# A change to a kernel

A Trainium2 kernel in raw Bass. Each change is traced through the code before it is run; then its result is given, and at the end why.

## The inputs

From the reference program:

~~~python
kernel_name = 'mk_decoder_postln_d1_seqx_r8_0cf0f8'
~~~

The reference program's inputs, by name, type and shape:

~~~text
x: float32 [4, 256, 256]
ctx_2048: float32 [4, 256, 256]
mask_Bx1xS2_ff0: float32 [4, 1, 256]
L0_attn_Wqkv: float32 [768, 256]
L0_attn_b_qkv: float32 [768]
L0_attn_Wout: float32 [256, 256]
L0_attn_b_out: float32 [256]
L0_ffn_w_fc: float32 [640, 256]
L0_ffn_w_proj: float32 [256, 640]
~~~

## The kernel

This version passes the check below. Parts that the changes do not touch are left out, as marked.

~~~python
from contextlib import ExitStack
import numpy as np
import concourse.bass as bass
from concourse import mybir
F32 = mybir.dt.float32
BF16 = mybir.dt.bfloat16
FP16 = mybir.dt.float16
I32 = mybir.dt.int32
ALU = mybir.AluOpType
ACT = mybir.ActivationFunctionType
AX = mybir.AxisListType
P = 128
B, S, D, H = 4, 256, 256, 16
HD = D // H
T = B * S
TB = T // P
DC = D // P
F = 640
FC = F // P
HALF = T // 2
HC = P // HD
# ... lines 22 to 24 left out
ROW_BIAS = HD * len(PRODUCTS)
ROW_MAX = ROW_BIAS + 3
ROWS = ROW_MAX + 3
TRI = P + 2 * P
MASKED = -1.0e9
LN_EPS = 1e-5
FP8_MAX = 448.0
FP8_EPS = 1e-12
EXPONENT = 0x7F800000
FP8_SMALLEST = 2.0 ** -6
H_SCALE = 0.25
BANK_SM, BANK_ST, BANK_O, BANK_Y = 0, 4, 6, 7
# ... lines 37 to 44 stand in the diff
                   alibi, out):
    es = ExitStack()
    with es:
        def sb(name, shape, dt=F32):
            return es.enter_context(nc.sbuf_tensor(name, shape, dt))
        def sem(name):
            return es.enter_context(nc.semaphore(name))
        xT = sb("xT", [P, DC, T])
        x_res = sb("x_res", [P, TB, D])
        wqk = sb("wqk", [P, DC, 4, P])
        bqk = sb("bqk", [P, 4])
        wv = sb("wv", [P, DC, D])
        bv = sb("bv", [P, D])
        bo = sb("bo", [P, D])
        wo = sb("wo", [P, DC, D])
        wfc = sb("wfc", [P, DC, F])
        wpj = sb("wpj", [P, FC, D])
        wfc_t = sb("wfc_t", [P, DC, F], FP16)
        wpj_t = sb("wpj_t", [P, FC, D], FP16)
        w_low = sb("w_low", [P, FC * D], FP16)
        kv_ctx = sb("kv_ctx", [P, TB, D])
        kv_q = sb("kv_q", [P, TB, D], BF16)
        maskb = sb("maskb", [P, B, D])
        ones_b = sb("ones_b", [3, T], BF16)
        ident = sb("ident", [P, P], BF16)
        ident_f = sb("ident_f", [P, P])
        mask_qk = sb("mask_qk", [P, 2, P], BF16)
        mask_kq = sb("mask_kq", [P, 2, P], BF16)
        qk_t = sb("qk_t", [P, 2, HALF])
        qk_r = sb("qk_r", [P, 2, HALF])
        parts = sb("parts", [P, 3, 2, B, DC * S], BF16)
        stack_q = sb("stack_q", [P, B * H * S], BF16)
# ... lines 77 to 81 left out
        negm_p = sb("negm_p", [P, 2, 2, P // HC, HC], BF16)
        negm_T = sb("negm_T", [3 * HC, 2, S], BF16)
# ... lines 84 to 88 left out
        r1 = x_res
# ... lines 90 to 97 left out
        sc = sb("sc", [P, 32])
        qe = sb("qe", [P, 2, 2 * D])
# ... lines 100 to 106 left out
        h_hi = over(stack_k, 0, [P, FC, T], FP16)
        h_lo = over(stack_k, FC * T, [P, FC, T], FP16)
        x_qT = over(stack_k, 2 * FC * T, [P, DC, T], BF16)
        x2_hi = over(stack_k, (2 * FC + DC) * T, [P, DC, T], FP16)
        x2_lo = over(stack_k, (2 * FC + 2 * DC) * T, [P, DC, T], FP16)
        x2 = over(parts, 0, [P, TB, D], F32)
        x1m = over(parts, 2 * TB * D, [P, TB, D], F32)
        y_out = over(parts, 4 * TB * D, [P, TB, D], F32)
        x1 = over(stack_q, 0, [P, TB, D], F32)
        x_q = over(stack_q, 2 * TB * D, [P, TB, D], BF16)
        hu, hs = qk_t, qk_r
        magic = xT[:].rearrange("p c (a n) -> p (c a) n", n=D)
# ... lines 119 to 125 stand in the diff
        bq_done = sem("bq_done")
        qk_mm, qk_f32, qk_p0, qk_r1, qk_p1, qk_p2 = (sem(n) for n in (
            "qk_mm", "qk_f32", "qk_p0", "qk_r1", "qk_p1", "qk_p2"))
        stacked = [sem(f"stacked_{b}") for b in range(B)]
        stack_ready = sem("stack_ready")
        stack_const = sem("stack_const")
        v_mm, v_done, vb_done = sem("v_mm"), sem("v_done"), sem("vb_done")
        smax_mm, smax_red, mparts, mT_mm, mT_done, mrows = (sem(n) for n in (
            "smax_mm", "smax_red", "mparts", "mT_mm", "mT_done", "mrows"))
        st_mm, exp_done, pv_mm, o_copied = (sem(n) for n in (
            "st_mm", "exp_done", "pv_mm", "o_copied"))
        ot_mm, rden_done, o_done, oT_mm, oT_done, y_mm, r1_done = (sem(n) for n in (
            "ot_mm", "rden_done", "o_done", "oT_mm", "oT_done", "y_mm", "r1_done"))
        stat_done, aggr_done = sem("stat_done"), sem("aggr_done")
        ve_done, pow_done, rstd_done = sem("ve_done"), sem("pow_done"), sem("rstd_done")
        x1_done, x1m_done = sem("x1_done"), sem("x1m_done")
# ... lines 142 to 151 stand in the diff
        f1_mm, hu_done, hs_done, hhi_done, hlo_done, f2_mm, r3_done, y_done = (sem(n) for n in (
            "f1_mm", "hu_done", "hs_done", "hhi_done", "hlo_done", "f2_mm", "r3_done", "y_done"))
        stored = sem("stored")
        def wait(eng, s, value):
            if isinstance(value, int) and value <= 0:
# ... lines 157 to 165 left out
        def cols(b, i, first, count):
            at = (b * H + i) * S + first
            return slice(at, at + count) if isinstance(b, int) else bass.ds(at, count)
# ... lines 169 to 172 left out
        def diag(bank):
            return ps[:, bank, :].rearrange("p (a c) -> p a c", c=2 * P)[:, :, 0:P]
        units = [(half, j) for half in range(2) for j in range(4)]
        def unit_part(n, i):
            half, j = units[n]
            return parts[:, i, j // 2, 2 * half:2 * half + 2, (j % 2) * S:(j % 2 + 1) * S]
        def head(i):
            return HC * (i % 2) + i // 2
        blk_ctx = es.enter_context(nc.Block())
# ... lines 182 to 199 stand in the diff
                sp.wait_ge(stacked[b], 12 * 16)
                sp.nop().then_inc(stack_ready, 1)
            out_v = out.rearrange("b (c p) n -> p (b c) n", p=P)
            for n in range(B - 1):
                sp.wait_ge(y_done, 2 * n + 2)
                sp.dma_start(out_v[:, 2 * n:2 * n + 2, :], y_out[:, 2 * n:2 * n + 2, :]).then_inc(stored, 16)
            for k in range(TB - 2, TB):
                sp.wait_ge(y_done, k + 1)
                sp.dma_start(out_v[:, k:k + 1, :], y_out[:, k:k + 1, :]).then_inc(stored, 16)
            sp.wait_ge(stored, 16 * (B + 1))
        @blk_ctx.gpsimd
        def _(pool):
# ... lines 212 to 216 left out
            nc.gpsimd.memset(negm_p[:], 0.0).then_inc(zeros, 1)
# ... lines 218 to 220 left out
            nc.gpsimd.memset(mask_qk[:], 0.0)
            nc.gpsimd.memset(mask_kq[:], 0.0)
            step(nc.gpsimd.memset(ident_f[:], 0.0))
            nc.gpsimd.affine_select(out=mask_qk[:], in_=mask_qk[:], compare_op=ALU.is_ge, fill=MASKED,
# ... lines 225 to 229 left out
            nc.gpsimd.tensor_copy(ident[:], ident_f[:]).then_inc(consts, 1)
# ... lines 231 to 233 left out
            pool.dma_start(stack_k[ROW_BIAS:ROW_BIAS + 3, :].rearrange("p (b n) -> p b n", b=B),
                           alibi.unsqueeze(1).to_broadcast([3, B, H * S])).then_inc(stack_const, 16)
            def third_part(n):
                pool.wait_ge(qk_p1, n + 1)
                nc.gpsimd.tensor_tensor(out=unit_part(n, 2), in0=qk_r[:, n % 2, :].rearrange("p (b t) -> p b t", b=2),
                                        in1=unit_part(n, 1), op=ALU.subtract).then_inc(qk_p2, 1)
# ... lines 240 to 244 left out
            def rstds(n, of=(0, 1)):
                first, last = of[0], of[-1]
                wait_apart(pool, aggr_done, 2 * n + last + 1)
                later = isinstance(n, int) and n >= B
                side = n % 2 if later else 0
                if later and n >= B + 2 and first == 0:
                    u = n - 2 - B
                    pool.wait_ge(x2_done if u < B else y_done, 2 * (u % B) + 2)
                nc.gpsimd.tensor_scalar(ve[:, side, first:last + 1], mv[:, side, first:last + 1, 1], LN_EPS, None,
                                        ALU.add).then_inc(ve_done, 1)
                if later:
                    nc.gpsimd.tensor_scalar(nmean[:, side, first:last + 1], mv[:, side, first:last + 1, 0], -1.0,
                                            None, ALU.mult)
                before = n + (1 if len(of) == 1 and first == 1 else 0)
                pool.wait_ge(ve_done, before + 1)
                nc.gpsimd.tensor_tensor(out=rstd[:, side, first:last + 1], in0=ve[:, side, first:last + 1],
                                        in1=expo[:, first:last + 1], op=ALU.pow)\
                    .then_inc(pow_done if later else rstd_done, 1)
                if later:
                    pool.wait_ge(pow_done, before - B + 1)
                    nc.gpsimd.tensor_tensor(out=nbias[:, side, first:last + 1], in0=nmean[:, side, first:last + 1],
                                            in1=rstd[:, side, first:last + 1], op=ALU.mult).then_inc(rstd_done, 1)
            def add_mask(b):
                pool.wait_ge(x1_done, 2 * b + 2)
                nc.gpsimd.tensor_tensor(out=x1m[:, 2 * b:2 * b + 2, :], in0=x1[:, 2 * b:2 * b + 2, :],
# ... lines 270 to 273 left out
            pool.wait_ge(ld["x"], 16)
            pool.wait_ge(ld["bo"], 16)
            nc.gpsimd.tensor_tensor(out=x_res[:], in0=x_res[:],
                                    in1=bo[:].unsqueeze(1).to_broadcast([P, TB, D]),
                                    op=ALU.add).then_inc(xres_done, 1)
            pool.wait_ge(wsum, 2)
            step(nc.gpsimd.partition_all_reduce(sc[:, 4:6], sc[:, 2:4], P, bass.bass_isa.ReduceOp.add))
            step(nc.gpsimd.tensor_scalar(sc[:, 14:16], sc[:, 4:6], 1.0 / (D * F), 1e-5, ALU.mult, ALU.max))
            nc.gpsimd.tensor_scalar(sc[:, 16:18], sc[:, 14:16], 0.7, None, ALU.mult)
            nc.gpsimd.tensor_scalar(sc[:, 18:20], sc[:, 14:16], -0.7, None, ALU.mult)
            step(nc.gpsimd.tensor_tensor(out=sc[:, 22:23], in0=sc[:, 14:15], in1=sc[:, 14:15], op=ALU.mult))
            step(nc.gpsimd.tensor_tensor(out=sc[:, 23:24], in0=sc[:, 22:23], in1=sc[:, 15:16], op=ALU.mult))
            nc.gpsimd.tensor_scalar(sc[:, 24:25], sc[:, 23:24], H_SCALE ** -2, None, ALU.mult)\
                .then_inc(tern_done, 1)
            def round_context(n):
# ... lines 289 to 291 left out
                nc.gpsimd.tensor_tensor(out=kv_q[:, 2 * n:2 * n + 2, :], in0=k2, in1=m2, op=ALU.subtract)\
                    .then_inc(kvq_done, 1)
            def body(b, prev, nxt):
                if not prev:
                    round_context(0)
                    round_context(1)
# ... lines 298 to 304 stand in the diff
                if prev:
                    rstds(b - 1)
            body(0, False, True)
            with pool.Fori(1, B - 1) as b:
                body(b, True, True)
            body(B - 1, True, False)
            add_mask(B - 2)
            rstds(B - 1)
# ... lines 313 to 320 stand in the diff
                pool.wait_ge(hs_done, n + 1)
                nc.gpsimd.tensor_scalar(h_hi[:, hc, half * HALF:(half + 1) * HALF], hs[:, n % 2, :], 1.0, 0.0,
                                        ALU.mult, ALU.add).then_inc(hhi_done, 1)
            for n in range(2 * FC):
                hidden_high(n)
            for n in range(2 * B, 3 * B - 1):
                rstds(n)
            rstds(3 * B - 1, (0,))
            rstds(3 * B - 1, (1,))
        @blk_ctx.scalar
        def _(act):
            act.dma_start(bqk[:], b_qk).then_inc(ld["bqk"], 16)
# ... lines 333 to 340 stand in the diff
                act.wait_ge(qk_mm, n + 1)
                wait(act, qk_r1, n - 1)
                nc.scalar.activation(qk_t[:, n % 2, :], ps[:, 4 + n % 4, :], ACT.Identity, bias=bqk[:, j:j + 1],
                                     scale=HD ** -0.5 if j < 2 else 1.0).then_inc(qk_f32, 1)
# ... lines 345 to 362 stand in the diff
            act.wait_ge(wsum, 1)
            sum_weights(wpj, 3)
            def exps(b, p):
                for i in (2 * p, 2 * p + 1):
# ... lines 367 to 369 left out
                    nc.scalar.activation(pT[:, i % P_SLOTS, :], ps[:, BANK_ST + i % 2, 0:TRI], ACT.Exp)\
                        .then_inc(exp_done, 1)
            def copy_o(b, i):
                act.wait_ge(pv_mm, b * GROUPS + 2 * i + 2)
                wait(act, ot_mm, b * 2)
                nc.scalar.activation(o_raw[:, 2 * i:2 * i + 2, :].rearrange("p g q -> p (g q)"),
                                     ps[:, BANK_O, :], ACT.Copy).then_inc(o_copied, 1)
            def copy_oT(b):
                act.wait_ge(oT_mm, b + 1)
# ... lines 379 to 388 stand in the diff
                                     v_nat[:, blocks(b), :].rearrange("p k (h d) -> p k h d", h=H), ACT.Copy)\
                    .then_inc(vb_done, 1)
            def body(b, prev, nxt):
                for p in range(PAIRS):
# ... lines 393 to 395 left out
                    if p == 2:
                        send_max(b, 1)
                        copy_values(b)
                    if p == 4 and prev:
                        copy_oT(b - 1)
                    if p == 5:
# ... lines 402 to 408 stand in the diff
            body(0, False, True)
            with act.Fori(1, B - 1) as b:
                body(b, True, True)
            body(B - 1, True, False)
            copy_o(B - 1, 1)
            act.wait_ge(y_mm, B - 1)
            for i in range(2):
                act.wait_ge(oT_mm, B + i)
                nc.scalar.activation(oT[:, :, i * P:(i + 1) * P],
                                     ps[:, BANK_SM + 2 + i, 0:D].rearrange("p (c q) -> p c q", c=DC), ACT.Copy)\
                    .then_inc(oT_done, 1)
            def turned(n):
                act.wait_ge(xqT_mm, n + 1)
                nc.scalar.activation(x_qT[:, :, n * S:(n + 1) * S],
                                     ps[:, n % 2, 0:S].bitcast(BF16).rearrange("p (c t) -> p c t", c=DC),
                                     ACT.Copy).then_inc(xqT_done, 1)
# ... lines 425 to 430 left out
            def x2_high(n):
                act.wait_ge(x2T_mm, n + 1)
                nc.scalar.activation(x2_hi[:, :, n * S:(n + 1) * S],
                                     ps[:, 4 + n % 2, :].rearrange("p (c t) -> p c t", c=DC), ACT.Copy)\
                    .then_inc(x2hi_done, 1)
            def hidden(n):
                act.wait_ge(f1_mm, n + 1)
                nc.scalar.activation(hu[:, n % 2, :], ps[:, F1_BANKS[n % 4], :], ACT.Relu, scale=H_SCALE)\
                    .then_inc(hu_done, 1)
                act.wait_ge(hu_done, n + 1)
                wait(act, hlo_done, n - 1)
                nc.scalar.activation(hs[:, n % 2, :], hu[:, n % 2, :], ACT.Square).then_inc(hs_done, 1)
            for n in range(B + 2):
                if n >= 2:
                    norm(x2, n - 2, B + n - 2, x2_done)
                    if n == B + 1:
                        hidden(1)
# ... lines 448 to 450 left out
                if n == B:
                    hidden(0)
            for n in range(2, 2 * FC):
                hidden(n)
# ... lines 455 to 457 left out
        def _(dve):
# ... lines 459 to 464 left out
            dve.wait_ge(ld["bqk"], 16)
            v.tensor_scalar(bqk[:, 0:2], bqk[:, 0:2], HD ** -0.5, None, ALU.mult).then_inc(bq_done, 1)
            def qk_parts(n):
                wait(dve, qk_p2, n - 1)
# ... lines 469 to 476 stand in the diff
                    dve.wait_ge(ld["bv"], 16)
                v.tensor_tensor(out=v_nat[:, 2 * n:2 * n + 2, :],
                                in0=ps[:, n, :].rearrange("p (k n) -> p k n", k=2),
                                in1=bv[:].unsqueeze(1).to_broadcast([P, 2, D]), op=ALU.add)\
                    .then_inc(v_done, 1)
            def fp8_scale(amax, scale, inverse, done):
                step(v.tensor_scalar(sc[:, 20:21], amax, FP8_EPS, None, ALU.max))
                step(v.reciprocal(sc[:, 21:22], sc[:, 20:21]))
                v.tensor_scalar(scale, sc[:, 21:22], FP8_MAX, None, ALU.mult).then_inc(done, 1)
                v.tensor_scalar(inverse, sc[:, 20:21], 1.0 / FP8_MAX, None, ALU.mult).then_inc(done, 1)
            def rounding(dst, y):
                step(v.tensor_scalar(dst.bitcast(I32), y.bitcast(I32), EXPONENT, None, ALU.bitwise_and))
                return v.tensor_scalar(dst, dst, FP8_SMALLEST, 1.5 * 2.0 ** 20, ALU.max, ALU.mult)
            for n in range(4):
                qk_parts(n)
            dve.wait_ge(ld["ctx"], 16)
            v.tensor_reduce(sc[:, 0:1], kv_ctx[:].rearrange("p a n -> p (a n)"), AX.X, ALU.max,
# ... lines 494 to 497 left out
            fp8_scale(sc[:, 1:2], sc[:, 8:9], sc[:, 9:10], ctx_scaled)
            def row_max(b, p):
# ... lines 500 to 504 left out
                bank = BANK_SM + 2 * (p % 2)
# ... lines 506 to 508 left out
            def max_parts(b, half):
                done = 6 * (2 * b + half)
                dve.wait_ge(smax_red, b * PAIRS + 4 * half + 4)
                wait(dve, mT_mm, 2 * b + half - 1)
                if isinstance(b, int) and b == 0 and half == 0:
                    dve.wait_ge(zeros, 1)
# ... lines 515 to 530 left out
            def copy_max(b, half):
                dve.wait_ge(mT_mm, 2 * b + half + 1)
                wait(dve, mrows, 16 * (2 * b + half - 1))
                v.tensor_copy(negm_T[:, half, :], ps[0:3 * HC, MT_BANK[half], TRI:512].bitcast(BF16))\
                    .then_inc(mT_done, 1)
            def normalise(b, i, bank):
# ... lines 537 to 541 left out
                for c in range(DC):
                    last = v.tensor_tensor(out=o_nrm[:, i, c * P:(c + 1) * P].rearrange("p (h d) -> p h d", d=HD),
# ... lines 544 to 546 left out
                last.then_inc(o_done, 1)
            def add_residual(b):
                dve.wait_ge(y_mm, b + 1)
                v.tensor_tensor(out=r1[:, blocks(b), :], in0=ps[:, BANK_Y, :].rearrange("p (k n) -> p k n", k=2),
                                in1=x_res[:, blocks(b), :], op=ALU.add).then_inc(r1_done, 1)
# ... lines 552 to 562 left out
            def statistics(rows, n, parity, summed, count):
                wait_apart(dve, summed, count)
# ... lines 565 to 567 left out
            def first_norm(b):
                dve.wait_ge(rstd_done, b + 1)
                for i in range(2):
                    v.tensor_scalar(x1[:, block(b, i), :], r1[:, block(b, i), :], mv[:, 0, i, 0:1],
                                    rstd[:, 0, i:i + 1], ALU.subtract, ALU.mult).then_inc(x1_done, 1)
                dve.wait_ge(x1_done, 2 * b + 2)
                v.tensor_reduce(amax[:, b:b + 1] if isinstance(b, int) else amax[:, bass.ds(b, 1)],
                                x1[:, blocks(b), :], AX.XY, ALU.max, apply_absolute_value=True).then_inc(b_max, 1)
            def ternarise(i):
                w2, wt2 = ((wfc, wfc_t), (wpj, wpj_t))[i]
                w2, wt2 = w2[:].rearrange("p a n -> p (a n)"), wt2[:].rearrange("p a n -> p (a n)")
                dve.wait_ge(tern_done, 1 + i)
                step(v.tensor_scalar(w_low[:], w2, sc[:, 18 + i:19 + i], None, ALU.is_lt))
                v.scalar_tensor_tensor(wt2, w2, sc[:, 16 + i:17 + i], w_low[:], ALU.is_gt, ALU.subtract)\
                    .then_inc(tern_done, 1)
            def context_magic(n):
                dve.wait_ge(kv_scaled, n + 1)
                k2 = kv_ctx[:, 2 * n:2 * n + 2, :]
                step(v.tensor_scalar(k2, k2, FP8_MAX, -FP8_MAX, ALU.min, ALU.max))
                rounding(magic[:, 2 * n:2 * n + 2, :], kv_ctx[:, 2 * n:2 * n + 2, :]).then_inc(kv_magic, 1)
            def body(b, prev, nxt):
                for p in range(PAIRS):
                    if prev and p == 2:
                        normalise(b - 1, 0, BANK_Y)
                        normalise(b - 1, 1, BANK_O)
                    if nxt:
# ... lines 594 to 596 left out
                    if nxt and p == 3:
                        max_parts(b + 1, 0)
                    if nxt and p == 4:
                        copy_max(b + 1, 0)
                    if nxt and p == 7:
                        max_parts(b + 1, 1)
                    if prev and p == 5:
                        add_residual(b - 1)
                    if prev and p == 7:
# ... lines 606 to 613 stand in the diff
                row_max(0, p)
                if p == 3:
# ... lines 616 to 623 stand in the diff
            with dve.Fori(1, B - 1) as b:
                body(b, True, True)
            body(B - 1, True, False)
            normalise(B - 1, 0, BANK_SM)
            normalise(B - 1, 1, BANK_SM + 1)
            for i in range(2):
                k = 2 * (B - 1) + i
                dve.wait_ge(y_mm, B + i)
                v.tensor_tensor(out=r1[:, k, :], in0=ps[:, BANK_ST + i, 0:D], in1=x_res[:, k, :], op=ALU.add)\
# ... lines 633 to 637 left out
            dve.wait_ge(b_max, B)
            v.tensor_reduce(sc[:, 10:11], amax[:], AX.X, ALU.max).then_inc(x_max, 1)
            dve.wait_ge(x_all, 1)
            fp8_scale(sc[:, 11:12], sc[:, 12:13], sc[:, 13:14], xs_done)
            dve.wait_ge(xs_done, 1)
            def unit(a, n):
# ... lines 644 to 651 stand in the diff
                    wait(dve, xq_done, n - 1)
                    v.tensor_scalar(m.bitcast(I32), y.bitcast(I32), EXPONENT, None, ALU.bitwise_and)\
                        .then_inc(q_step, 1)
                elif k == 2:
                    v.tensor_scalar(m, m, FP8_SMALLEST, 1.5 * 2.0 ** 20, ALU.max, ALU.mult).then_inc(q_step, 1)
                elif k == 3:
                    v.scalar_tensor_tensor(y, y, -FP8_MAX, m, ALU.max, ALU.add).then_inc(q_step, 1)
                else:
                    v.tensor_tensor(out=unit(x_q, n), in0=y, in1=m, op=ALU.subtract).then_inc(xq_done, 1)
            def cross_residual(n, k):
                if k == 0:
                    dve.wait_ge(xa_mm, n + 1)
                    dve.wait_ge(x1m_done, n + 1)
                    v.scalar_tensor_tensor(unit(r1, n), ps[:, 2 + n % 2, :], sc[:, 25:26], unit(x1m, n),
                                           ALU.mult, ALU.add).then_inc(r2_done, 1)
                elif k == 1:
                    dve.wait_ge(r2_done, n + 1)
                    sums_of_block(lambda i: r1[:, 2 * n + i, :], B + n, 0)
                elif k == 2:
# ... lines 671 to 673 left out
            def x2_low(n):
                dve.wait_ge(x2hi_done, n + 1)
                v.tensor_tensor(out=x2_lo[:, :, n * S:(n + 1) * S],
                                in0=ps[:, 4 + n % 2, :].rearrange("p (c t) -> p c t", c=DC),
                                in1=x2_hi[:, :, n * S:(n + 1) * S], op=ALU.subtract).then_inc(x2lo_done, 1)
            def hidden(n):
                half, hc = divmod(n, FC)
                dve.wait_ge(hhi_done, n + 1)
                v.tensor_tensor(out=h_lo[:, hc, half * HALF:(half + 1) * HALF], in0=hs[:, n % 2, :],
                                in1=h_hi[:, hc, half * HALF:(half + 1) * HALF], op=ALU.subtract)\
                    .then_inc(hlo_done, 1)
            def last_residual(n):
                dve.wait_ge(f2_mm, n + 1)
                v.scalar_tensor_tensor(unit(r1, n), ps[:, 2 + n, :], sc[:, 24:25], unit(x2, n),
                                       ALU.mult, ALU.add).then_inc(r3_done, 1)
                statistics(lambda i: r1[:, 2 * n + i, :], 2 * B + n, (2 * B + n) % 2, r3_done, n + 1)
            for n in range(B + 2):
# ... lines 691 to 694 left out
                        cross_residual(n - 1, 0)
                if 1 <= n < B + 1:
                    for k in range(1, 4):
                        cross_residual(n - 1, k)
                if n == 0:
# ... lines 700 to 714 stand in the diff
                dve.wait_ge(f2_mm, B + i)
                v.scalar_tensor_tensor(r1[:, 2 * n + i, :], ps[:, LAST_BANKS[i], i * D:(i + 1) * D], sc[:, 24:25],
                                       x2[:, 2 * n + i, :], ALU.mult, ALU.add).then_inc(r3_done, 1)
                dve.wait_ge(r3_done, B + i)
                sums_of_block(lambda i: r1[:, 2 * n + i, :], 3 * B - 1, i)
                aggregate(3 * B - 1, (3 * B - 1) % 2, (i,))
        @blk_ctx.tensor
        def _(pe):
# ... lines 723 to 740 stand in the diff
            pe.wait_ge(ld["xT1"], 16)
            for n in range(TB // 2):
                for i in range(2):
                    k = 2 * n + i
                    for c in range(DC):
                        last = mm(ps[:, n, i * D:(i + 1) * D], xT[:, c, k * P:(k + 1) * P], wv[:, c, :],
                                  start=(c == 0), stop=(c == DC - 1))
                last.then_inc(v_mm, 1)
            def score_max(b, p):
                wait(pe, smax_red, b * PAIRS + p - 1)
                if p == 6:
                    pe.wait_ge(mT_done, 2 * b + 1)
                if p == 3:
                    wait(pe, mT_done, 2 * b)
                for e in range(2):
                    i, bank = 2 * p + e, BANK_SM + 2 * (p % 2) + e
                    mm(diag(bank), ident[:], mask_qk[:], start=True, stop=False, skip_group_check=True)
                    mm(ps[:, bank, 0:P], stack_q[0:ROW_MAX, cols(b, i, 0, P)], stack_k[0:ROW_MAX, cols(b, i, 0, P)],
                       start=False, stop=False, skip_group_check=True)
                    last = mm(ps[:, bank, P:TRI], stack_q[0:ROW_MAX, cols(b, i, P, P)],
                              stack_k[0:ROW_MAX, cols(b, i, 0, S)], start=False, stop=True, skip_group_check=True)
                last.then_inc(smax_mm, 1)
            def scores(b, p):
                if p % 4 == 0:
                    pe.wait_ge(mrows, 16 * (2 * b + p // 4 + 1))
                for i in (2 * p, 2 * p + 1):
                    wait(pe, exp_done, b * H + i - 1)
                    bank = BANK_ST + i % 2
                    mm(diag(bank), ident[:], mask_kq[:], start=True, stop=False, skip_group_check=True)
                    mm(ps[:, bank, 0:S], stack_k[0:ROWS, cols(b, i, 0, P)], stack_q[0:ROWS, cols(b, i, 0, S)],
                       start=False, stop=False, skip_group_check=True)
                    mm(ps[:, bank, S:TRI], stack_k[0:ROWS, cols(b, i, P, P)], stack_q[0:ROWS, cols(b, i, P, P)],
                       start=False, stop=True, skip_group_check=True).then_inc(st_mm, 1)
            def max_to_rows(b, half):
                pe.wait_ge(mparts, 6 * (2 * b + half + 1))
                spare = ps[:, MT_BANK[half], TRI:512]
                for i in range(2):
                    last = nc.tensor.transpose(spare[:, i * P // 2:(i + 1) * P // 2].bitcast(BF16),
                                               negm_p[:, half, i, :, :].rearrange("p a h -> p (a h)"), ident[:])
                last.then_inc(mT_mm, 1)
            def values(b, g):
# ... lines 782 to 788 stand in the diff
                o = (g % 2) * S
                for k in range(2):
                    for j in range(4):
                        prob = pT[:, (4 * g + j) % P_SLOTS, :]
                        last = mm(ps[32 * j:32 * j + 32, BANK_O, o + k * P:o + S],
                                  v_ones[:, k, head(4 * g + j), :],
                                  prob[:, 0:S] if k == 0 else prob[:, S:TRI], start=(k == 0), stop=(k == 1),
                                  skip_group_check=True)
                last.then_inc(pv_mm, 1)
            def queries_down(b, i, bank):
                if i == 0:
                    pe.wait_ge(o_copied, 2 * b + 2)
                if isinstance(b, int) and b == B - 1 and i == 0:
                    pe.wait_ge(mT_done, 2 * B)
                for g in range(GROUPS):
                    last = nc.tensor.transpose(ps[:, bank, g * P:(g + 1) * P],
                                               o_raw[:, g, i * P:(i + 1) * P], ident_f[:])
                last.then_inc(ot_mm, 1)
            def features_down(b):
                pe.wait_ge(o_done, 2 * b + 2)
                for i in range(2):
                    for c in range(DC):
                        last = nc.tensor.transpose(ps[:, BANK_Y, c * S + i * P:c * S + (i + 1) * P],
                                                   o_nrm[:, i, c * P:(c + 1) * P], ident_f[:])
                last.then_inc(oT_mm, 1)
            def project(b):
                pe.wait_ge(oT_done, b + 1)
                for i in range(2):
                    for c in range(DC):
                        last = mm(ps[:, BANK_Y, i * D:(i + 1) * D], oT[:, c, i * P:(i + 1) * P], wo[:, c, :],
                                  start=(c == 0), stop=(c == DC - 1))
                last.then_inc(y_mm, 1)
            def body(b, prev, nxt):
                for p in range(PAIRS):
                    scores(b, p)
                    if p == 0 and prev and nxt:
# ... lines 825 to 827 left out
                    if nxt:
# ... lines 829 to 833 left out
                    if p == 4 and nxt:
                        max_to_rows(b + 1, 0)
                    if p == 0 and prev:
                        values(b - 1, 3)
                    if p == 1 and prev:
                        queries_down(b - 1, 0, BANK_Y)
                        queries_down(b - 1, 1, BANK_O)
# ... lines 841 to 858 stand in the diff
            with pe.Fori(1, B - 1) as b:
                body(b, True, True)
            body(B - 1, True, False)
            values(B - 1, 3)
            queries_down(B - 1, 0, BANK_SM)
            queries_down(B - 1, 1, BANK_SM + 1)
            for i in range(2):
                pe.wait_ge(o_done, 2 * (B - 1) + i + 1)
                for c in range(DC):
                    last = nc.tensor.transpose(ps[:, BANK_SM + 2 + i, c * P:(c + 1) * P],
                                               o_nrm[:, i, c * P:(c + 1) * P], ident_f[:])
                last.then_inc(oT_mm, 1)
            for i in range(2):
                pe.wait_ge(oT_done, B + i)
                for c in range(DC):
                    last = mm(ps[:, BANK_ST + i, 0:D], oT[:, c, i * P:(i + 1) * P], wo[:, c, :],
                              start=(c == 0), stop=(c == DC - 1))
                last.then_inc(y_mm, 1)
            pe.wait_ge(kvq_done, 4)
            pe.wait_ge(r1_done, B + 1)
            def turn_values(n):
                pe.wait_ge(xq_done, n + 1)
                wait(pe, xqT_done, n - 1)
                tr = ps[:, n % 2, 0:S].bitcast(BF16)
                for i in range(2):
                    for c in range(DC):
                        last = nc.tensor.transpose(tr[:, c * S + i * P:c * S + (i + 1) * P],
                                                   x_q[:, 2 * n + i, c * P:(c + 1) * P], ident[:])
                last.then_inc(xqT_mm, 1)
            def cross(n):
                pe.wait_ge(xqT_done, n + 1)
                wait(pe, r2_done, n - 1)
                for i in range(2):
                    k = 2 * n + i
                    for c in range(DC):
                        last = mm(ps[:, 2 + n % 2, i * D:(i + 1) * D], x_qT[:, c, k * P:(k + 1) * P],
                                  kv_q[:, 2 * n + c, :], start=(c == 0), stop=(c == DC - 1))
                last.then_inc(xa_mm, 1)
            def turn_x2(n):
                pe.wait_ge(x2_done, 2 * n + 2)
                wait(pe, x2lo_done, n - 1)
                for i in range(2):
                    for c in range(DC):
                        last = nc.tensor.transpose(ps[:, 4 + n % 2, c * S + i * P:c * S + (i + 1) * P],
                                                   x2[:, 2 * n + i, c * P:(c + 1) * P], ident_f[:])
                last.then_inc(x2T_mm, 1)
            def hidden(n):
                half, hc = divmod(n, FC)
                if hc == 0:
                    pe.wait_ge(x2lo_done, 2 * half + 2)
                wait(pe, hu_done, n - 3)
                for c in range(DC):
                    for part in (x2_hi, x2_lo):
                        last = mm(ps[:, F1_BANKS[n % 4], :], wfc_t[:, c, hc * P:(hc + 1) * P],
                                  part[:, c, half * HALF:(half + 1) * HALF],
                                  start=(c == 0 and part is x2_hi), stop=(c == DC - 1 and part is x2_lo))
                last.then_inc(f1_mm, 1)
            def back(n):
# ... lines 917 to 943 stand in the diff
                        hidden(m)
            pe.wait_ge(r2_done, 4)
            for n in range(EARLY, 2 * FC):
                hidden(n)
            for n in range(B):
                back(n)
def kernel(x, ctx_2048, mask_Bx1xS2_ff0, L0_attn_Wqkv, L0_attn_b_qkv, L0_attn_Wout, L0_attn_b_out,
# ... lines 951 to 955 left out
    x, ctx, mask, wqkv, bqkv, wout, bout, wfc, wproj = (_np.asarray(a) for a in (
        x, ctx_2048, mask_Bx1xS2_ff0, L0_attn_Wqkv, L0_attn_b_qkv, L0_attn_Wout, L0_attn_b_out,
        L0_ffn_w_fc, L0_ffn_w_proj))
    w_qk = wqkv[:2 * D].reshape(4, HC, HD, D).transpose(3, 0, 2, 1).reshape(D, 4 * P)
    b_qk = bqkv[:2 * D].reshape(4, HC, HD).transpose(2, 1, 0).reshape(P, 4)
    slopes = 1.0 / 2.0 ** (_np.arange(1, H + 1, dtype=_np.float32) * _np.float32(8.0 / H))
    alibi = _np.arange(1 - S, 1, dtype=_np.float32)[None, :] * slopes.astype(_np.float32)[:, None]
    alibi = alibi.reshape(DC, HC, S).transpose(1, 0, 2).reshape(H * S)
    alibi_parts = _np.zeros((3, H * S), dtype=_mybir.dt.np(BF16))
    for part in range(3):
        alibi_parts[part] = alibi
        alibi = alibi - alibi_parts[part].astype(_np.float32)
    arrays = {
        "x_nat": x, "x_tr": x.reshape(T, D).T, "ctx_in": ctx, "mask_in": mask, "w_qk": w_qk, "b_qk": b_qk,
        "w_v": wqkv[2 * D:].T, "b_v": bqkv[2 * D:], "w_out": wout.T, "b_out": bout,
        "w_fc": wfc.T, "w_proj": wproj.T, "alibi": alibi_parts,
# ... lines 972 to 980 left out
~~~

## The check

Each version is built for the chip and then run in the instruction-level simulator with its race detector on. The run must end, and the outputs must be finite and agree with the reference within bounds. A version can fail by a data race, a semaphore race, a deadlock, NaN or inf, wrong values, a read of memory that it has not written, or a refusal by the build. The simulator fills memory that was never written with NaN and refuses most reads of bytes that still belong to an earlier tile. The race detector takes semaphore waits and drains, with what follows from them, as order. Queue order serves between TensorE's matmuls and transposes, except in the row-tile case below; on another engine it does not order a compute instruction's write after an earlier compute instruction's read, whatever the distance. It also counts as data races, when nothing orders them, two engines on one PSUM bank and 32-partition quadrant, reads included; two matmuls from different row tiles of one tiling mode into one bank and quadrant; and two Pool instructions in which different Q7 cores both read or both write the same 16 partitions, the cores being counted from each operand's start partition. A wait on an engine's compute instruction covers its earlier compute instructions. Most reads of SBUF or PSUM bytes last written under another tensor's name are refused, padding included.

## Change 1, to the kernel above

~~~diff
--- before.py
+++ after.py
@@ -37,8 +37,13 @@
 MT_BANK = (1, 3)
 F1_BANKS = (6, 7, 0, 1)
 LAST_BANKS = (5, 0)
-WARM = (34, 5, 2)
-WARM_UP = 20
+WARM_START = 20
+WARM_MAXIMA = 4
+WARM_SCALE = 68
+WARM_TURNED = 4
+WARM_UNIT = 10
+MAGIC_PAIRS = (2, 3)
+RESIDUAL_AT = 3
 EARLY = 4
 P_SLOTS = 8
 def decoder_kernel(nc, x_nat, x_tr, ctx_in, mask_in, w_qk, b_qk, w_v, b_v, w_out, b_out, w_fc, w_proj,
@@ -119,7 +124,7 @@
         xy = kv_ctx
         ps = es.enter_context(nc.psum_tensor("ps", [P, 8, 512], F32))
         ld = {n: sem("ld_" + n) for n in (
-            "xT0", "xT1", "wqk", "bqk", "x", "wv", "bv", "bo", "wo", "wfc", "wpj", "ctx", "mask")}
+            "xT0", "xT1", "wq0", "wqk", "bqk", "x", "wv", "bv", "bo", "wo", "wfc", "wpj", "ctx", "mask")}
         zeros, consts = sem("zeros"), sem("consts")
         pool_step = sem("pool_step")
         xres_done = sem("xres_done")
@@ -142,10 +147,10 @@
         dve_step = sem("dve_step")
         ctx_max, ctx_all, x_max, x_all, xs_done = (sem(n) for n in (
             "ctx_max", "ctx_all", "x_max", "x_all", "xs_done"))
-        wsum, wall = sem("wsum"), sem("wall")
+        wsum = sem("wsum")
         kvq_done, tern_done, ctx_scaled, kv_scaled, kv_magic = (sem(n) for n in (
             "kvq_done", "tern_done", "ctx_scaled", "kv_scaled", "kv_magic"))
-        b_max, q_step = sem("b_max"), sem("q_step")
+        b_max, q_step, x_scaled = sem("b_max"), sem("q_step"), sem("x_scaled")
         xq_done, xqT_mm, xqT_done, xa_mm, r2_done = (sem(n) for n in (
             "xq_done", "xqT_mm", "xqT_done", "xa_mm", "r2_done"))
         x2_done, x2T_mm, x2hi_done, x2lo_done = (sem(n) for n in ("x2_done", "x2T_mm", "x2hi_done", "x2lo_done"))
@@ -182,18 +187,23 @@
         @blk_ctx.sync
         def _(sp):
             xt_v = x_tr.rearrange("(c p) t -> p c t", p=P)
-            sp.dma_start(wqk[:], w_qk.rearrange("(c p) n -> p c n", p=P)).then_inc(ld["wqk"], 16)
+            wqk_v = w_qk.rearrange("(c p) (j n) -> p c j n", p=P, j=4)
+            sp.dma_start(wqk[:, :, 0, :], wqk_v[:, :, 0, :]).then_inc(ld["wq0"], 16)
             sp.dma_start(xT[:, :, 0:HALF], xt_v[:, :, 0:HALF]).then_inc(ld["xT0"], 16)
+            sp.dma_start(wqk[:, :, 1:4, :], wqk_v[:, :, 1:4, :]).then_inc(ld["wqk"], 16)
             sp.dma_start(xT[:, :, HALF:T], xt_v[:, :, HALF:T]).then_inc(ld["xT1"], 16)
-            sp.dma_start(wo[:], w_out.rearrange("(c p) n -> p c n", p=P)).then_inc(ld["wo"], 16)
-            sp.dma_start(x_res[:], x_nat.rearrange("b (c p) n -> p (b c) n", p=P)).then_inc(ld["x"], 16)
-            sp.dma_start(bo[:], b_out.partition_broadcast(P)).then_inc(ld["bo"], 16)
             for b in range(B):
                 for qk, stack in ((0, stack_q), (1, stack_k)):
                     for g, pair in sorted(enumerate(PRODUCTS), key=lambda product: product[1][qk]):
                         sp.wait_ge((qk_p0, qk_p1, qk_p2)[pair[qk]], 4 * (b // 2) + 2 * qk + 2)
                         sp.dma_start(stack[HD * g:HD * (g + 1), cols(b, 0, 0, H * S)],
                                      parts[:, pair[qk], qk, b, :]).then_inc(stacked[b], 16)
+                if b == 0:
+                    sp.dma_start(x_res[:], x_nat.rearrange("b (c p) n -> p (b c) n", p=P)).then_inc(ld["x"], 16)
+                    sp.dma_start(bo[:], b_out.partition_broadcast(P)).then_inc(ld["bo"], 16)
+                    sp.dma_start(wfc[:], w_fc.rearrange("(c p) n -> p c n", p=P)).then_inc(ld["wfc"], 16)
+                    sp.dma_start(wpj[:], w_proj.rearrange("(c p) n -> p c n", p=P)).then_inc(ld["wpj"], 16)
+                    sp.dma_start(wo[:], w_out.rearrange("(c p) n -> p c n", p=P)).then_inc(ld["wo"], 16)
             sp.dma_start(maskb[:], mask_in.rearrange("b a n -> (a b) n").partition_broadcast(P))\
                 .then_inc(ld["mask"], 16)
             for b in range(2, B):
@@ -298,7 +308,6 @@
                 if not nxt:
                     round_context(2)
                     round_context(3)
-                if not nxt:
                     pool.wait_ge(ld["mask"], 16)
                     add_mask(0)
                     add_mask(1)
@@ -313,8 +322,15 @@
             pool.wait_ge(x_max, 1)
             nc.gpsimd.partition_all_reduce(sc[:, 11:12], sc[:, 10:11], P, bass.bass_isa.ReduceOp.max)\
                 .then_inc(x_all, 1)
+            def scale_x1(n):
+                pool.wait_ge(xs_done, 1)
+                nc.gpsimd.tensor_scalar(xy[:, 2 * n:2 * n + 2, :], x1[:, 2 * n:2 * n + 2, :], sc[:, 12:13], FP8_MAX,
+                                        ALU.mult, ALU.min).then_inc(x_scaled, 1)
+            for n in range(1, B):
+                scale_x1(n)
+            rstds(B)
             add_mask(B - 1)
-            for n in range(B, 2 * B):
+            for n in range(B + 1, 2 * B):
                 rstds(n)
             def hidden_high(n):
                 half, hc = divmod(n, FC)
@@ -333,8 +349,8 @@
             act.dma_start(wv[:], w_v.rearrange("(c p) n -> p c n", p=P)).then_inc(ld["wv"], 16)
             act.dma_start(bv[:], b_v.partition_broadcast(P)).then_inc(ld["bv"], 16)
             act.dma_start(kv_ctx[:], ctx_in.rearrange("b (c p) n -> p (b c) n", p=P)).then_inc(ld["ctx"], 16)
-            act.dma_start(wfc[:], w_fc.rearrange("(c p) n -> p c n", p=P)).then_inc(ld["wfc"], 16)
-            act.dma_start(wpj[:], w_proj.rearrange("(c p) n -> p c n", p=P)).then_inc(ld["wpj"], 16)
+            act.wait_ge(zeros, 1)
+            nc.scalar.activation(sc[:, 31:32], negm_p[:, 0, 0, 0, 0:1], ACT.Exp)
             act.wait_ge(bq_done, 1)
             def qk_first(n):
                 half, j = units[n]
@@ -345,18 +361,30 @@
                 act.wait_ge(qk_f32, n + 1)
                 nc.scalar.activation(unit_part(n, 0), qk_t[:, n % 2, :].rearrange("p (b t) -> p b t", b=2),
                                      ACT.Copy).then_inc(qk_p0, 1)
+            def qk_second(n):
+                act.wait_ge(qk_r1, n + 1)
+                nc.scalar.activation(unit_part(n, 1), qk_r[:, n % 2, :].rearrange("p (b t) -> p b t", b=2),
+                                     ACT.Copy).then_inc(qk_p1, 1)
+            def send_max(b, half):
+                act.wait_ge(mT_done, 2 * b + half + 1)
+                act.dma_start(stack_q[ROW_MAX:ROW_MAX + 3, cols(b, HC * half, 0, HC * S)], negm_T[:, half, :])\
+                    .then_inc(mrows, 16)
             def sum_weights(w, col):
                 nc.scalar.activation(pT[:].rearrange("p a n -> p (a n)")[:, 0:FC * D],
                                      w[:].rearrange("p a n -> p (a n)"), ACT.Abs,
                                      accum_out=sc[:, col:col + 1]).then_inc(wsum, 1)
-            for n in range(4):
+            for n in range(8):
                 qk_first(n)
-            for n in range(4, 8):
-                qk_first(n)
+                if n % 4 > 0:
+                    qk_second(n - 1)
+                if n == 3:
+                    qk_second(n)
             act.wait_ge(ctx_scaled, 1)
             for n in range(B):
                 nc.scalar.activation(kv_ctx[:, 2 * n:2 * n + 2, :], kv_ctx[:, 2 * n:2 * n + 2, :], ACT.Copy,
                                      scale=sc[:, 8:9]).then_inc(kv_scaled, 1)
+            qk_second(7)
+            send_max(0, 0)
             act.wait_ge(ld["wfc"], 16)
             sum_weights(wfc, 2)
             act.wait_ge(ld["wpj"], 16)
@@ -379,10 +407,6 @@
                 wait(act, y_mm, b)
                 nc.scalar.activation(oT[:].rearrange("p c q -> p (c q)"), ps[:, BANK_Y, :], ACT.Copy)\
                     .then_inc(oT_done, 1)
-            def send_max(b, half):
-                act.wait_ge(mT_done, 2 * b + half + 1)
-                act.dma_start(stack_q[ROW_MAX:ROW_MAX + 3, cols(b, HC * half, 0, HC * S)], negm_T[:, half, :])\
-                    .then_inc(mrows, 16)
             def copy_values(b):
                 wait(act, pv_mm, b * GROUPS)
                 nc.scalar.activation(v_ones[:, :, :, 0:HD],
@@ -402,7 +426,6 @@
                         copy_o(b, 0)
                         if nxt:
                             send_max(b + 1, 0)
-            send_max(0, 0)
             act.wait_ge(v_done, 4)
             act.wait_ge(consts, 2)
             act.wait_ge(wsum, 2)
@@ -469,8 +492,6 @@
                 t3, r3 = (a[:, n % 2, :].rearrange("p (b t) -> p b t", b=2) for a in (qk_t, qk_r))
                 dve.wait_ge(qk_p0, n + 1)
                 v.tensor_tensor(out=r3, in0=t3, in1=unit_part(n, 0), op=ALU.subtract).then_inc(qk_r1, 1)
-                dve.wait_ge(qk_r1, n + 1)
-                v.tensor_copy(unit_part(n, 1), r3).then_inc(qk_p1, 1)
             def values_out(n):
                 dve.wait_ge(v_mm, n + 1)
                 if n == 0:
@@ -606,8 +627,8 @@
                         first_norm(b - 1)
                     if not prev and p in (4, 6):
                         context_magic(p // 2 - 2)
-                    if not nxt and p in (1, 3):
-                        context_magic(2 + p // 2)
+                    if not nxt and p in MAGIC_PAIRS:
+                        context_magic(2 + MAGIC_PAIRS.index(p))
                     if not nxt and p == 5:
                         ternarise(0)
             for p in range(PAIRS):
@@ -616,8 +637,8 @@
                     max_parts(0, 0)
                 if p == 4:
                     copy_max(0, 0)
-                if p % 2 == 0:
-                    qk_parts(4 + p // 2)
+                if p < 3 or p == 4:
+                    qk_parts(4 + min(p, 3))
             max_parts(0, 1)
             body(0, False, True)
             dve.wait_ge(xres_done, 1)
@@ -644,8 +665,12 @@
                 return a[:, 2 * n:2 * n + 2, :].rearrange("p a n -> p (a n)")
             def quantise(n, k):
                 x, y, m = unit(x1, n), unit(xy, n), qe[:, n % 2, :]
-                if k > 0:
-                    dve.wait_ge(q_step, 4 * n + k)
+                if k == 0 and n > 0:
+                    return
+                if k == 1 and n > 0:
+                    dve.wait_ge(x_scaled, n)
+                elif k > 0:
+                    dve.wait_ge(q_step, 3 * n + k)
                 if k == 0:
                     v.tensor_scalar(y, x, sc[:, 12:13], FP8_MAX, ALU.mult, ALU.min).then_inc(q_step, 1)
                 elif k == 1:
@@ -700,15 +725,16 @@
                     dve.wait_ge(xs_done, 2)
                     step(v.tensor_tensor(out=sc[:, 25:26], in0=sc[:, 13:14], in1=sc[:, 9:10], op=ALU.mult))
                 if n == B + 1:
-                    for m in range(2):
-                        hidden(m)
+                    hidden(0)
                 if n >= 2:
                     x2_low(n - 2)
                 if n == B:
                     ternarise(1)
-            for n in range(2, 2 * FC):
+            for n in range(1, 2 * FC):
                 hidden(n)
-            for n in range(B - 1):
+                if n == 2 * FC - RESIDUAL_AT:
+                    last_residual(0)
+            for n in range(1, B - 1):
                 last_residual(n)
             n = B - 1
             for i in range(2):
@@ -723,18 +749,23 @@
             mm = nc.tensor.matmul
             pe.wait_ge(zeros, 1)
             idle = negm_p[:, 0].rearrange("p i a h -> p (i a h)")
-            for n in range(WARM_UP):
+            for n in range(WARM_START):
                 mm(ps[:, n % 4, 0:2 * P], idle[:, 0:P], idle, start=True, stop=True)
-            pe.wait_ge(ld["wqk"], 16)
+            def keep_warm(count, bank):
+                for n in range(count):
+                    mm(ps[:, bank, 0:2 * P], ident[:], mask_qk[:], start=True, stop=True)
             def project_qk(n):
                 half, j = units[n]
                 if j == 0:
                     pe.wait_ge(ld[f"xT{half}"], 16)
+                if n == 1:
+                    pe.wait_ge(ld["wqk"], 16)
                 wait(pe, qk_f32, n - 3)
                 for c in range(DC):
                     last = mm(ps[:, 4 + n % 4, :], wqk[:, c, j, :], xT[:, c, half * HALF:(half + 1) * HALF],
                               start=(c == 0), stop=(c == DC - 1))
                 last.then_inc(qk_mm, 1)
+            pe.wait_ge(ld["wq0"], 16)
             for n in range(4):
                 project_qk(n)
             pe.wait_ge(ld["wv"], 16)
@@ -782,7 +813,6 @@
                 pe.wait_ge(exp_done, b * H + 4 * g + 4)
                 if g == 0:
                     pe.wait_ge(vb_done, b + 1)
-                if g == 0:
                     wait(pe, o_done, 2 * b)
                 if g == 2:
                     pe.wait_ge(o_copied, 2 * b + 1)
@@ -841,18 +871,19 @@
                     if p == 3 and prev:
                         features_down(b - 1)
             project_qk(4)
-            project_qk(5)
             pe.wait_ge(consts, 3)
             pe.wait_ge(stacked[0], 12 * 16)
             pe.wait_ge(stack_const, 3 * 16)
             pe.wait_ge(v_done, 4)
             for p in range(PAIRS):
                 score_max(0, p)
-                if p in (1, 3):
-                    project_qk(6 + p // 2)
+                if p in (1, 2, 3):
+                    project_qk(4 + p)
                 if p == 4:
                     max_to_rows(0, 0)
-            pe.wait_ge(qk_f32, 8)
+                    pe.wait_ge(qk_f32, 8)
+                if p >= 4:
+                    keep_warm(WARM_MAXIMA, BANK_Y)
             pe.wait_ge(stacked[1], 12 * 16)
             pe.wait_ge(ld["wo"], 16)
             body(0, False, True)
@@ -917,27 +948,23 @@
                 pe.wait_ge(tern_done, 3)
                 pe.wait_ge(hlo_done, FC * (n // 2 + 1))
                 for i in range(2):
-                    k = 2 * n + i
+                    k, bank = 2 * n + i, LAST_BANKS[i] if n == B - 1 else 2 + n
                     for hc in range(FC):
                         for part in (h_hi, h_lo):
-                            last = mm(ps[:, LAST_BANKS[i] if n == B - 1 else 2 + n, i * D:(i + 1) * D], part[:, hc, k * P:(k + 1) * P],
+                            last = mm(ps[:, bank, i * D:(i + 1) * D], part[:, hc, k * P:(k + 1) * P],
                                       wpj_t[:, hc, :], start=(hc == 0 and part is h_hi),
                                       stop=(hc == FC - 1 and part is h_lo))
                     if i == 1 or n == B - 1:
                         last.then_inc(f2_mm, 1)
-            def keep_warm(count):
-                for n in range(count):
-                    mm(ps[:, F1_BANKS[0], :], ident[:], kv_q[:, 0:2, :].rearrange("p a n -> p (a n)"),
-                       start=True, stop=True)
-            keep_warm(WARM[0])
+            keep_warm(WARM_SCALE, F1_BANKS[0])
             for n in range(B + 2):
                 if n >= 2:
                     turn_x2(n - 2)
                 if n < B:
                     turn_values(n)
-                    keep_warm(WARM[2])
+                    keep_warm(WARM_TURNED, F1_BANKS[0])
                     cross(n)
-                    keep_warm(WARM[1])
+                    keep_warm(WARM_UNIT, F1_BANKS[0])
                 if n == B:
                     pe.wait_ge(tern_done, 2)
                     for m in range(EARLY):
~~~

### Trace

1. Hunks in order.
- Constants: `WARM`/`WARM_UP` become `WARM_START` and others; `MAGIC_PAIRS`, `RESIDUAL_AT` are new.
- Semaphores: `ld["wq0"]` and `x_scaled` added, `wall` removed.
- SP: `wqk` load split in two; `x_res`, `bo`, `wo` moved after the b=0 stack copies, joined by `wfc`, `wpj` from ACT.
- Pool: two `if not nxt` merged; `scale_x1(1..3)` writes `xy` from `x1`; `rstds(B)` moved before `add_mask(B-1)`.
- ACT: a dummy Exp into `sc[:, 31:32]`; `qk_second` takes over `unit_part(n, 1)` and `qk_p1`; `send_max` defined earlier, `send_max(0, 0)` issued before the weight sums.
- DVE: copy to `unit_part(n, 1)` removed; context_magic at p=2,3; `qk_parts(4..7)` at p=0,1,2,4; `quantise` recounted; `last_residual(0)` after `hidden(7)`.
- PE: the wq0 wait, `project_qk(5..7)` at p=1,2,3, new `keep_warm` on banks 7 and 6, a named `bank` in `back`.

2. Split load. `project_qk(0)` reads `wqk[:, c, 0, :]` after `pe.wait_ge(ld["wq0"], 16)`; at n=1 `pe.wait_ge(ld["wqk"], 16)` precedes j=1..3. Each semaphore has one DMA, so 16 means that all of it landed, as the Trainium skill's DMA page requires. Closed.

3. Moved loads: can SP hold back something it needs itself? For b=0 the waits reach `qk_p2` 4, hence units 0..3. Those need only `wq0`, `wqk`, `xT0`, `bqk`, all issued earlier. `ld["x"]` is waited by Pool below the definition of `third_part`; its calls stand in left-out lines. The b=0 copies need `third_part(0..3)`, and `qk_parts(3)` already needs `qk_p2` 2 before `ctx_max`. No printed line puts the x wait ahead of them. `ld["wo"]` is waited by PE after stacked[1].

4. Three-way split, first trips. ACT: first(0); first(1), second(0); first(2), second(1); first(3), second(2), second(3). `second(0)` waits `qk_r1` 1 from `qk_parts(0)`, which waits `qk_p0` 1. `qk_parts(2)` waits `qk_p2` 1, from `third_part(0)`, after `qk_p1` 1, given by `second(0)`. No cycle.
Could `qk_parts(n)` overwrite `qk_r[n % 2]` while ACT still reads unit n-2? It waits `qk_p2` n-1, whose Pool instruction waited `qk_p1` n-1, so the ACT read is covered. `qk_t` is protected by `wait(act, qk_r1, n - 1)`.

5. Later units, n=4..7. PE: project(4), score_max 0, score_max 1, project(5), score_max 2, project(6), score_max 3, project(7), score_max 4, transpose, wait `qk_f32` 8. DVE: row_max 0, parts 4, row_max 1, parts 5, row_max 2, parts 6, row_max 3, max_parts, row_max 4, copy_max, parts 7.
`parts(5)` needs `first(5)`, needing `qk_mm` 6 after score_max 1: available. `parts(6)` needs `qk_p2` 5, so `second(4)`, which follows `first(5)` on ACT. `first(7)` needs `qk_r1` 6 and `qk_mm` 8, neither needing score_max 4. So `qk_f32` 8 arrives.
`parts(7)` needs `qk_p2` 6, from `second(5)`, before `first(7)`. `second(7)` waits `qk_r1` 8, after copy_max's `mT_done` 1, so `send_max(0, 0)` then goes through. The weight sums follow, so Pool's `wsum` wait now depends on `third_part(4)` and `third_part(5)`. Their calls are left out; SP's x load depends only on 0..3. No printed line places the `wsum` wait before them.

6. `send_max` and `mrows`. PE waits 16 for `scores(0, 0)`. Can `send_max(0, 1)` mix its increments in? It sits at p=2 of ACT's body, behind exponentials that need `st_mm`, so behind PE's wait for 16. The row write starts at `ROW_MAX`; `score_max` reads rows below it. Closed.

7. Dummy Exp. It reads `negm_p[:, 0, 0, 0, 0:1]` after `zeros`, written by Pool's memset: initialised. `max_parts(0, 0)` later overwrites it on DVE; DVE by then has waited `qk_p0` from later ACT instructions, which cover it. Column 31 lies inside `[P, 32]`, and no printed line uses it.

8. `keep_warm` in setup. Bank 7 held `project_qk(7)` (4 + 7 % 4), read by ACT as `qk_first(7)`. `pe.wait_ge(qk_f32, 8)` comes before the first warm matmul at p=4. `ident` and `mask_qk` are covered by `consts` 3. Output is 256 columns, moving `[P, 2, P]` is 256 elements: sizes agree, though the output is written in two dimensions and the operand in three. The Trainium skill describes an operand as steps and counts, with no equal-rank rule. Values of -1e9 are finite and never read.

9. `keep_warm` on bank 6. Before the loop, `queries_down(B - 1, 0, ...)` waited `o_copied` 8, so the last ACT read of BANK_O is over. In the loop, warm runs occur only for n<B; `hidden(0)` first writes bank 6 at n=B. Same engine, full row tile. Closed.

10. `scale_x1`. `xy` is `kv_ctx`, which Pool's `round_context` read. Does anything order that write after Pool's own read? Pool's all-reduce increments `x_all`, DVE waits it and later increments `xs_done`, and Pool waits `xs_done` 1. That chain covers the earlier Pool reads, and DVE's `x1` writes and `sc[:, 12:13]`. The operands start at partition 0, in SBUF.

11. `quantise` counts. n=0: q_step 1,2,3,4 against waits 1,2,3,4. n=1: k=1 waits `x_scaled` 1, makes 5; k=2 waits 3+2=5, makes 6; k=3 waits 6, makes 7; k=4 waits 7. n=3: k=1 makes 11; waits 11, 12, 13 meet. `qe` reuse keeps `wait(dve, xq_done, n - 1)`.

12. Pool reorder. `rstds(B)` waits aggr_done 10, from `cross_residual(0)`, which needs `x1m_done` 1 and r2; add_mask 0..2 are earlier. `add_mask(3)` is needed only by `cross_residual(3, 0)`. No cycle. The three scalings precede the wait, so `x_scaled` 1..3 do not hang on it.

13. Early `last_residual(0)`. DVE after `hidden(7)` waits `f2_mm` 1. PE must first finish hidden(9): `hu_done` 6, already implied by `hhi_done` 8. `back(0)` then waits `tern_done` 3 (ternarise(1) at n=B) and `hlo_done` 5: both met. Does it overwrite `mv` side 0 while Pool still reads it for n=6? DVE's `hhi_done` 8 follows all rstds(4..7) on Pool, so those reads are over. `r1` unit 0's ACT reader is behind x2hi. Bank 2's last reader is covered by `r2_done` 4, while PE goes on to bank 3. The body of `aggregate` is left out; nothing printed makes it wait for `rstds(8)`.

14. DVE hidden order. `hidden(0)` at n=5, then 1..9; ACT's `hidden(2)` waits `hlo_done` 1, met. ACT `hidden(1)` waits no `hlo_done`. `MAGIC_PAIRS` calls 2 and 3 in order, ahead of ternarise(0).

15. Every new access closes on a wait. The riskiest is `scale_x1` writing `kv_ctx` bytes, closed by `pool.wait_ge(xs_done, 1)`; next is the warm matmul's bank 7, closed by `qk_f32` 8. Remaining doubt lies in left-out Pool and statistics lines. The forecast is a pass.

Verdict before the run: it passes the check (chance of passing: 82 in 100).

### Result

The version passed the check.

## Why change 1 passed

A near version read memory that it had not written, or went out of bounds:

~~~text
RuntimeError: Attempt to read data for sbuf tensor qe (id: 52) accessed memory that's uninitialized
~~~

From that version to this one:

~~~diff
--- before.py
+++ after.py
@@ -666,9 +666,11 @@
             def quantise(n, k):
                 x, y, m = unit(x1, n), unit(xy, n), qe[:, n % 2, :]
+                if k == 0 and n > 0:
+                    return
                 if k == 1 and n > 0:
                     dve.wait_ge(x_scaled, n)
                 elif k > 0:
                     dve.wait_ge(q_step, 3 * n + k)
-                if k == 0 and n == 0:
+                if k == 0:
                     v.tensor_scalar(y, x, sc[:, 12:13], FP8_MAX, ALU.mult, ALU.min).then_inc(q_step, 1)
                 elif k == 1:
~~~

The place that could break most easily is the dispatch in `quantise`. The change moves the scaling of units 1 to 3 to Pool's `scale_x1`, so DVE has nothing to do at k = 0 for those units. The line that keeps this right is `if k == 0 and n > 0:` with `return`.

The near version had no return and guarded only the scaling, with `if k == 0 and n == 0:`. A call with k = 0 and n = 1 then misses that branch and every `elif`, and lands in the final `else`: `v.tensor_tensor(out=unit(x_q, n), in0=y, in1=m, op=ALU.subtract).then_inc(xq_done, 1)`. There `m` is `qe[:, 1, :]`, which only k = 1 of an odd unit first writes. The message names `qe` as uninitialized; unit 1 is likely the read, since the message gives no index. That call would also raise `xq_done` too early (not run).

The rule comes from the code and the message: a skipped step must not reach the catch-all branch, which does another step's work; in the near version that branch read `qe` bytes not yet written, and the simulator refused the read.

The `q_step` counts hold with the return or without it, since the final `else` raises only `xq_done`. Unit 0 raises `q_step` to 4, each later unit adds 3, and the waits `3 * n + k` ask for 5, 6 and 7 in unit 1. The `y` input is ordered by `dve.wait_ge(x_scaled, n)`.

On a chip. No chip run of this version is shown, and a pass in the simulator leaves that open.

The trace in hindsight. Step 11 came nearest: its counts of 5, 6, 7 for n = 1 and 11, 12, 13 for n = 3 are right, but they would be the same in the near version, whose stray call raises `xq_done` and not `q_step`. So the recount alone could not tell the two versions apart. The step did not quote the `return` or ask which branch k = 0 would reach, and step 15 ranked `scale_x1` and bank 7 as riskiest instead.

Steps 3 and 5 rested on left-out lines for where `third_part` is called, and step 13 on the unprinted body of `aggregate`. The run settles those doubts for the simulator: it ended, with no race or deadlock. It also settles step 8's two-dimensional output against a three-dimensional operand for this build.

To carry over. When a step of an if/elif chain moves to another engine, trace the skipped index through every branch down to the final `else`, and ask who wrote the operands there, besides recounting the semaphore.
